# Transformer layer: layer norm, causal attention, and top-two expert feed-forward

A Trainium2 kernel in raw Bass, and a series of changes to it. Each change is traced through the code, then its result is given.

The kernel normalises 16 token tiles, projects them to queries, keys and values, and stores queries and keys to DRAM as three-part bf16 splits. Attention then runs in eight steps of four heads. In each step 48 A units compute scores for the row maximum, and 48 B units, one step behind, recompute scores with the negated maximum added through extra operand rows. The Scalar engine takes exponentials into three `prob` slots, the Pool engine masks the diagonal blocks, and the tensor engine multiplies by the values, with the row sum carried in a column of ones. A top-two gate and a loop over tiles and experts then add the feed-forward part. Each engine has its own instruction stream, and counting semaphores order the engines' accesses to the eight PSUM banks, the operand halves and the staging buffers.

## The inputs

The reference program's inputs, by name, type and shape:

~~~text
L0_attn_x: float32 [2, 1024, 128]
L0_attn_W_Q: float32 [128, 128]
L0_attn_W_K: float32 [128, 128]
L0_attn_W_V: float32 [128, 128]
L0_attn_W_O: float32 [128, 128]
L0_ffn_Wg: float32 [8, 128]
L0_ffn_W1: float32 [8, 352, 128]
L0_ffn_W2: float32 [8, 128, 352]
L0_ffn_W3: float32 [8, 352, 128]
~~~

## The kernel

This version passes the check below.

~~~python
from contextlib import ExitStack
import concourse.bass as bass
from concourse import mybir
ALU = mybir.AluOpType
ACT = mybir.ActivationFunctionType
AX_X = mybir.AxisListType.X
F32 = mybir.dt.float32
BF16 = mybir.dt.bfloat16
U32 = mybir.dt.uint32
P = 128
NEG = -3.0e38
def layer_kernel(nc, x_in, wqkv_in, wo_in, wg_in, w1_in, w3_in, w2_in, out):
    NB, S, D = x_in.shape
    NH = 16
    HD = D // NH
    E = wg_in.shape[1]
    FH = w1_in.shape[1] // E
    FC = -(-FH // P)
    TAIL = FH - (FC - 1) * P
    NT = NB * S // P
    TB = S // P
    G = 4
    NG = NH // G
    ITS = NB * NG
    CH = 512
    SCALE = float(HD) ** -0.5
    TERMS = 6
    KR = TERMS * HD
    Q_PART = [0, 0, 1, 1, 0, 2]
    K_PART = [0, 1, 0, 1, 2, 0]
    A_UNITS = [(i, j, c) for i in range(TB) for j in range(G) for c in range(i * P // CH + 1)]
    NA = len(A_UNITS)
    EARLY = 16
    B_STEPS = [(c, k) for c in range(S // CH) for k in range((c + 1) * CH // P)]
    NS = len(B_STEPS)
    NBU = NS * G
    DIAG = TB
    PSLOTS = 3
    def a_cols(u):
        i, j, c = A_UNITS[u]
        return min((i + 1) * P - c * CH, CH)
    def b_first(n):
        c, k = B_STEPS[n]
        return max(k * P - c * CH, 0)
    with ExitStack() as ctx:
        def sb(name, shape, dt):
            return ctx.enter_context(nc.sbuf_tensor(name, shape, dt))
        def sem(name):
            return ctx.enter_context(nc.semaphore(name))
        q_dram = nc.dram_tensor("q_parts", [NB * NH, KR, S], BF16).ap()
        k_dram = nc.dram_tensor("k_parts", [NB * NH, KR, S], BF16).ap()
        bank = [ctx.enter_context(nc.psum_tensor(f"bank{i}", [P, CH], F32)) for i in range(8)]
        ps_a, ps_b, ps_o, ps_m, ps_t = bank[0:2], bank[2:4], bank[4:6], bank[6], bank[7]
        ps_m16 = ps_m[:, :].bitcast(BF16)
        x = sb("x", [P, NT, D], F32)
        xn = sb("xn", [P, NT, D], F32)
        xnT = sb("xnT", [P, NT * P], F32)
        xh = sb("xh", [P, NT * P], BF16)
        xl = sb("xl", [P, NT * P], BF16)
        stats = sb("stats", [P, NT, 6], F32)
        mv = sb("mv", [P, NT, 2], F32)
        veps = sb("veps", [P, NT], F32)
        sdev = sb("sdev", [P, NT], F32)
        rstd = sb("rstd", [P, NT], F32)
        identf = sb("identf", [P, P], F32)
        identb = sb("identb", [P, P], BF16)
        causal = sb("causal", [P, CH], F32)
        iota8 = sb("iota8", [P, E], F32)
        wqkv = sb("wqkv", [P, 3 * D], F32)
        wo = sb("wo", [P, D], F32)
        wg = sb("wg", [P, E], F32)
        rest = sb("rest", [P, 2, CH], F32)
        vall = sb("vall", [P, ITS, TB, G * HD], F32)
        vw = sb("vw", [P, 2, TB, G, 32], F32)
        qa = sb("qa", [P, 2, 2, S], BF16)
        ka = sb("ka", [P, 2, G, S], BF16)
        qb = sb("qb", [P, 2, 2, S], BF16)
        kb = sb("kb", [P, 2, G, S], BF16)
        junk = sb("junk", [P, 2, CH], BF16)
        mpart = sb("mpart", [P, 2, TB, G, 2], F32)
        nmax = sb("nmax", [P, TB, G], F32)
        nmr = sb("nmr", [P, 2, TB, G], F32)
        mt = sb("mt", [P, TB, G, 3], BF16)
        mrow = sb("mrow", [3 * G, S], BF16)
        prob = sb("prob", [P, PSLOTS, G, CH], F32)
        flat = prob[:, :, :, :].rearrange("p a b c -> p (a b c)").bitcast(BF16)
        part = [[flat[:, (3 * w + i) * NB * S:(3 * w + i + 1) * NB * S] for i in range(3)] for w in range(2)]
        osb = sb("osb", [P, CH], F32)
        rden = sb("rden", [P, 4, G], F32)
        attn = sb("attn", [P, NB, TB, NG, G * HD], F32)
        HP = FC * P
        wst = sb("wst", [P, 2, HP], F32)
        w1p = sb("w1p", [P, 2, E, HP], BF16)
        w3p = sb("w3p", [P, 2, E, HP], BF16)
        w2p = sb("w2p", [P, 2, E, HP], BF16)
        th = sb("th", [P, HP], F32)
        ha = sb("ha", [P, HP], F32)
        hf = sb("hf", [P, HP], F32)
        hh = sb("hh", [P, HP], BF16)
        hl = sb("hl", [P, HP], BF16)
        res = x
        lg = sb("lg", [P, NT, E], F32)
        sc = sb("sc", [P, NT, E], F32)
        r1 = sb("r1", [P, NT], F32)
        r2 = sb("r2", [P, NT], F32)
        top = sb("top", [P, NT, 8], F32)
        topi = sb("topi", [P, NT, 8], U32)
        topf = sb("topf", [P, NT, 8], F32)
        cw = sb("cw", [P, NT, E], F32)
        x_in_sem = sem("x_in")
        wqkv_in_sem = sem("wqkv_in")
        w_in = sem("w_in")
        pool_const = sem("pool_const")
        op_zero = sem("op_zero")
        kb_one = sem("kb_one")
        pad_zero = sem("pad_zero")
        dve = sem("dve_chain")
        veps_ready = sem("veps_ready")
        sdev_ready = sem("sdev_ready")
        xn_ready = sem("xn_ready")
        xT_done = sem("xT_done")
        xnT_ready = sem("xnT_ready")
        xh_ready = sem("xh_ready")
        xl_ready = sem("xl_ready")
        qk_proj = sem("qk_proj")
        hi_ready = sem("hi_ready")
        rest_ready = sem("rest_ready")
        mid_ready = sem("mid_ready")
        lo_ready = sem("lo_ready")
        parts_out = sem("parts_out")
        v_proj = sem("v_proj")
        v_ready = sem("v_ready")
        logits_done = sem("logits_done")
        ex_in = sem("ex_in")
        ex_ready = sem("ex_ready")
        a_loaded = [sem(f"a_loaded{i}") for i in range(2)]
        b_loaded = [sem(f"b_loaded{i}") for i in range(2)]
        m_loaded = sem("m_loaded")
        a_scores = sem("a_scores")
        a_used = sem("a_used")
        max_chain = sem("max_chain")
        mt_ready = sem("mt_ready")
        mT_done = sem("mT_done")
        mrow_ready = sem("mrow_ready")
        b_scores = sem("b_scores")
        exp_done = sem("exp_done")
        masked = sem("masked")
        vw_ready = sem("vw_ready")
        pv_done = sem("pv_done")
        osb_ready = sem("osb_ready")
        oT_done = sem("oT_done")
        rden_ready = sem("rden_ready")
        attn_ready = sem("attn_ready")
        yT_done = sem("yT_done")
        yT_ready = sem("yT_ready")
        y_done = sem("y_done")
        y_added = sem("y_added")
        w_stage = [sem(f"w_stage{i}") for i in range(2)]
        w_hi = sem("w_hi")
        w_lo = sem("w_lo")
        h_done = sem("h_done")
        th_ready = sem("th_ready")
        ha_ready = sem("ha_ready")
        hf_ready = sem("hf_ready")
        hh_ready = sem("hh_ready")
        hl_ready = sem("hl_ready")
        y2_done = sem("y2_done")
        y2_used = sem("y2_used")
        out_done = sem("out_done")
        block = ctx.enter_context(nc.Block())
        W_PIECES = [(k, e) for e in range(E) for k in range(3)]
        def w_areas(k):
            if k < 2:
                return [(slice(0, P), slice(0, FH))]
            return [(slice(0, P), slice(0, (FC - 1) * P)), (slice(0, TAIL), slice((FC - 1) * P, HP))]
        @block.sync
        def _(sp):
            for b in range(NB):
                sp.dma_start(x[:, b * TB:(b + 1) * TB, :],
                             x_in[b].rearrange("(t p) d -> p t d", p=P)).then_inc(x_in_sem, 16)
            sp.dma_start(wqkv[:, :], wqkv_in).then_inc(wqkv_in_sem, 16)
            sp.dma_start(wo[:, :], wo_in).then_inc(w_in, 16)
            sp.dma_start(wg[:, :], wg_in).then_inc(w_in, 16)
            for b in range(NB):
                sp.wait_ge(lo_ready, 4 * (b + 1))
                for w, (dram, order) in enumerate(((q_dram, Q_PART), (k_dram, K_PART))):
                    for r in range(TERMS):
                        sp.dma_start(
                            dram[b * NH:(b + 1) * NH, r * HD:(r + 1) * HD, :],
                            part[w][order[r]][:, b * S:(b + 1) * S]).then_inc(parts_out, 16)
            sp.wait_ge(op_zero, 4)
            sp.wait_ge(kb_one, 2)
            def load(s, dst_q, dst_k, par, done):
                for jj in range(2):
                    sp.dma_start(dst_q[64 * jj:64 * jj + KR, par, :, :],
                                 q_dram[bass.ds(s * G + jj, 2, step=2)].rearrange("a r n -> r a n")).then_inc(done, 16)
                    sp.dma_start(dst_k[64 * jj:64 * jj + KR, par, jj::2, :],
                                 k_dram[bass.ds(s * G + jj, 2, step=2)].rearrange("a r n -> r a n")).then_inc(done, 16)
            def load_a(s, par):
                load(s, qa, ka, par, a_loaded[par])
            def load_b(s, par):
                load(s, qb, kb, par, b_loaded[par])
            def load_m(s, par):
                sp.wait_ge(mrow_ready, s + 1)
                for j in range(G):
                    r = 64 * (j % 2) + KR
                    sp.dma_start(qb[r:r + 3, par, j // 2, :], mrow[3 * j:3 * j + 3, :]).then_inc(m_loaded, 16)
            sp.wait_ge(parts_out, 16 * 2 * TERMS * NB)
            load_a(0, 0)
            def step(s, par, b_free, more):
                if more:
                    if b_free:
                        sp.wait_ge(a_scores, NA * s)
                    load_a(s + 1, 1 - par)
                if b_free:
                    if not (isinstance(s, int) and s == 1):
                        sp.wait_ge(b_scores, NBU * (s - 1))
                load_b(s, par)
                load_m(s, par)
            step(0, 0, False, True)
            step(1, 1, True, True)
            for s in range(2, 8):
                step(s, s % 2, True, s < 7)
            for n, (k, e) in enumerate(W_PIECES):
                if n >= 2:
                    sp.wait_ge(w_lo, n - 1)
                if k < 2:
                    sp.dma_start(wst[:, n % 2, 0:FH],
                                 (w1_in, w3_in)[k][:, e * FH:(e + 1) * FH]).then_inc(w_stage[n % 2], 32)
                else:
                    v = wst[:, n % 2, :].rearrange("p (c d) -> p c d", c=FC)
                    sp.dma_start(v[:, 0:FC - 1, :],
                                 w2_in[e, 0:(FC - 1) * P, :].rearrange("(c p) d -> p c d", p=P)).then_inc(w_stage[n % 2], 16)
                    sp.dma_start(v[0:TAIL, FC - 1, :], w2_in[e, (FC - 1) * P:FH, :]).then_inc(w_stage[n % 2], 16)
            sp.wait_ge(y2_used, NT * E)
            for b in range(NB):
                sp.dma_start(out[b].rearrange("(t p) d -> p t d", p=P),
                             res[:, b * TB:(b + 1) * TB, :]).then_inc(out_done, 16)
            sp.wait_ge(out_done, 16 * NB)
        @block.gpsimd
        def _(pool):
            pool.memset(identf[:, :], 0.0).then_inc(pool_const, 1)
            pool.memset(identb[:, :], 0.0).then_inc(pool_const, 1)
            pool.memset(causal[:, :], 0.0).then_inc(pool_const, 1)
            pool.wait_ge(pool_const, 3)
            pool.affine_select(out=identf[:, :], in_=identf[:, :], compare_op=ALU.not_equal, fill=1.0,
                               base=0, pattern=[[-1, P]], channel_multiplier=1).then_inc(pool_const, 1)
            pool.affine_select(out=identb[:, :], in_=identb[:, :], compare_op=ALU.not_equal, fill=1.0,
                               base=0, pattern=[[-1, P]], channel_multiplier=1).then_inc(pool_const, 1)
            pool.affine_select(out=causal[:, CH - P:CH], in_=causal[:, CH - P:CH], compare_op=ALU.is_ge, fill=NEG,
                               base=0, pattern=[[-1, P]], channel_multiplier=1).then_inc(pool_const, 1)
            pool.iota(iota8[:, :], pattern=[[1, E]], base=0, channel_multiplier=0,
                      allow_small_or_imprecise_dtypes=True).then_inc(pool_const, 1)
            for t in (qa, ka, qb, kb):
                pool.memset(t[:, :, :, :], 0.0).then_inc(op_zero, 1)
            pool.wait_ge(op_zero, 4)
            pool.memset(kb[32:64, :, 0::2, :], 1.0).then_inc(kb_one, 1)
            pool.wait_ge(kb_one, 1)
            pool.memset(kb[96:128, :, 1::2, :], 1.0).then_inc(kb_one, 1)
            pool.wait_ge(kb_one, 2)
            pool.memset(mpart[:, :, :, :, :], NEG).then_inc(pool_const, 1)
            pool.memset(vw[:, :, :, :, :], 0.0).then_inc(pool_const, 1)
            for t in (w1p, w3p):
                pool.memset(t[:, :, :, FH:HP], 0.0).then_inc(pad_zero, 1)
            pool.memset(w2p[:, :, :, (FC - 1) * P:HP], 0.0).then_inc(pad_zero, 1)
            pool.wait_ge(pool_const, 9)
            pool.memset(vw[:, :, :, :, HD:HD + 1], 1.0).then_inc(pool_const, 1)
            for c in range(NT // 4):
                pool.wait_ge(xh_ready, c + 1)
                sl = slice(c * CH, (c + 1) * CH)
                pool.tensor_tensor(xl[:, sl], xnT[:, sl], xh[:, sl], ALU.subtract).then_inc(xl_ready, 1)
            pool.wait_ge(v_ready, NT // 4)
            def vcopy(s, par):
                pool.tensor_copy(vw[:, par, :, :, 0:HD],
                                 vall[:, bass.ds(s, 1), :, :].rearrange("p a k (j d) -> p (a k) j d", j=G)).then_inc(vw_ready, 1)
            def step(s, par, do_a, do_b):
                if do_a:
                    if do_b and not (isinstance(s, int) and s == 1):
                        pool.wait_ge(pv_done, NS * (s - 1))
                    vcopy(s, par)
                if do_b:
                    d = 0
                    for n, (c, k) in enumerate(B_STEPS):
                        if k * P >= c * CH:
                            pool.wait_ge(exp_done, NBU * (s - 1) + G * (n + 1))
                            v = prob[:, n % PSLOTS, :, 0:P]
                            pool.affine_select(out=v, in_=v, compare_op=ALU.is_ge, fill=0.0, base=0,
                                               pattern=[[0, G], [1, P]], channel_multiplier=-1).then_inc(masked, 1)
                            d += 1
            for s in range(9):
                step(s, s % 2, s < 8, s > 0)
        @block.scalar
        def _(act):
            act.wait_ge(veps_ready, 1)
            act.activation(sdev[:, :], veps[:, :], ACT.Sqrt).then_inc(sdev_ready, 1)
            for c in range(NT // 4):
                sl = slice(c * CH, (c + 1) * CH)
                act.wait_ge(xnT_ready, c + 1)
                act.activation(xh[:, sl], xnT[:, sl], ACT.Copy).then_inc(xh_ready, 1)
            for n in range(2 * NT // 4 + 1):
                if n < 2 * NT // 4:
                    w, c = n % 2, n // 2
                    act.wait_ge(qk_proj, n + 1)
                    act.activation(part[w][0][:, c * CH:(c + 1) * CH], ps_b[n % 2][:, :], ACT.Copy).then_inc(hi_ready, 1)
                if n >= 1:
                    w, c = (n - 1) % 2, (n - 1) // 2
                    act.wait_ge(rest_ready, n)
                    act.activation(part[w][1][:, c * CH:(c + 1) * CH], rest[:, (n - 1) % 2, :], ACT.Copy).then_inc(mid_ready, 1)
            act.wait_ge(ex_in, 1)
            act.activation(sc[:, :, :], lg[:, :, :], ACT.Exp).then_inc(ex_ready, 1)
            def o_copy(s, c):
                act.wait_ge(pv_done, NS * (s - 1) + (G if c == 0 else NS))
                if not (isinstance(s, int) and s == 1 and c == 0):
                    act.wait_ge(oT_done, 2 * (s - 1) + c)
                act.activation(osb[:, :], ps_o[c][:, :], ACT.Copy).then_inc(osb_ready, 1)
            def step(s, par, do_a, do_b):
                for n in range(NS):
                    if do_b:
                        N = CH - b_first(n)
                        for j in range(G):
                            u = n * G + j
                            act.wait_ge(b_scores, NBU * (s - 1) + u + 1)
                            if j == 0 and not (isinstance(s, int) and s == 1 and n < PSLOTS):
                                act.wait_ge(pv_done, NS * (s - 1) + n - PSLOTS + 1)
                            act.activation(prob[:, n % PSLOTS, j, 0:N], ps_b[u % 2][:, 0:N],
                                           ACT.Exp, scale=SCALE).then_inc(exp_done, 1)
                        if n == 5:
                            o_copy(s, 0)
                    if do_a and n == 10:
                        act.wait_ge(mT_done, s + 1)
                        if not (isinstance(s, int) and s == 0):
                            act.wait_ge(m_loaded, 64 * s)
                        act.activation(mrow[:, :], ps_m16[0:3 * G, :], ACT.Copy).then_inc(mrow_ready, 1)
                if do_b:
                    o_copy(s, 1)
            for s in range(9):
                step(s, s % 2, s < 8, s > 0)
            act.wait_ge(pad_zero, 3)
            for n, (k, e) in enumerate(W_PIECES):
                act.wait_ge(w_stage[n % 2], 32 * (n // 2 + 1))
                for rows, cols in w_areas(k):
                    last = act.activation((w1p, w3p, w2p)[k][rows, 0, e, cols], wst[rows, n % 2, cols], ACT.Copy)
                last.then_inc(w_hi, 1)
            with act.Fori(0, NT) as t:
                for e in range(E):
                    n = t * E + e
                    act.wait_ge(h_done, n + 1)
                    act.activation(th[:, :], ps_a[0][:, 0:HP], ACT.Tanh, scale=0.5).then_inc(th_ready, 1)
                    act.wait_ge(hf_ready, n + 1)
                    act.activation(hh[:, :], hf[:, :], ACT.Copy).then_inc(hh_ready, 1)
        @block.vector
        def _(v):
            chain = [0]
            def link(ins):
                chain[0] += 1
                ins.then_inc(dve, 1)
                v.wait_ge(dve, chain[0])
            v.wait_ge(x_in_sem, 16 * NB)
            for t in range(NT):
                last = v.bn_stats(stats[:, t, :], x[:, t, :])
            link(last)
            for t in range(NT):
                last = v.bn_aggr(mv[:, t, :], stats[:, t, :])
            link(last)
            v.tensor_scalar(veps[:, :], mv[:, :, 1], 1e-5, None, ALU.add).then_inc(veps_ready, 1)
            v.wait_ge(sdev_ready, 1)
            link(v.reciprocal(rstd[:, :], sdev[:, :]))
            for t in range(NT):
                v.tensor_scalar(xn[:, t, :], x[:, t, :], mv[:, t, 0:1], rstd[:, t:t + 1],
                                ALU.subtract, ALU.mult).then_inc(xn_ready, 1)
            for c in range(NT // 4):
                v.wait_ge(xT_done, c + 1)
                v.tensor_copy(xnT[:, c * CH:(c + 1) * CH], ps_o[c % 2][:, :]).then_inc(xnT_ready, 1)
            for n in range(2 * NT // 4 + 1):
                if n < 2 * NT // 4:
                    w, c = n % 2, n // 2
                    v.wait_ge(hi_ready, n + 1)
                    if n >= 2:
                        v.wait_ge(lo_ready, n - 1)
                    v.tensor_tensor(rest[:, n % 2, :], ps_b[n % 2][:, :], part[w][0][:, c * CH:(c + 1) * CH],
                                    ALU.subtract).then_inc(rest_ready, 1)
                if n >= 1:
                    w, c = (n - 1) % 2, (n - 1) // 2
                    v.wait_ge(mid_ready, n)
                    v.tensor_tensor(part[w][2][:, c * CH:(c + 1) * CH], rest[:, (n - 1) % 2, :],
                                    part[w][1][:, c * CH:(c + 1) * CH], ALU.subtract).then_inc(lo_ready, 1)
            for c in range(NT // 4):
                v.wait_ge(v_proj, c + 1)
                b, k0 = c // 2, 4 * (c % 2)
                src = ps_a[c % 2][:, :].rearrange("p (k g d) -> p k g d", k=4, g=NG)
                dst = vall[:, b * NG:(b + 1) * NG, k0:k0 + 4, :].rearrange("p g k d -> p k g d")
                v.tensor_copy(dst, src).then_inc(v_ready, 1)
            v.wait_ge(logits_done, 1)
            lps = ps_m[:, 0:NT * E].rearrange("p (t e) -> p t e", e=E)
            link(v.tensor_reduce(r1[:, :], lps, AX_X, ALU.max))
            def rows(a):
                return a.rearrange("p (t o) -> p t o", o=1).to_broadcast([P, NT, E])
            v.tensor_tensor(lg[:, :, :], lps, rows(r1[:, :]), ALU.subtract).then_inc(ex_in, 1)
            v.wait_ge(ex_ready, 1)
            link(v.tensor_reduce(r1[:, :], sc[:, :, :], AX_X, ALU.add))
            link(v.reciprocal(r2[:, :], r1[:, :]))
            link(v.tensor_tensor(lg[:, :, :], sc[:, :, :], rows(r2[:, :]), ALU.mult))
            for t in range(NT):
                last = v.max(top[:, t, :], lg[:, t, :])
            link(last)
            for t in range(NT):
                last = v.max_index(topi[:, t, :], top[:, t, :], lg[:, t, :])
            link(last)
            link(v.tensor_copy(topf[:, :, :], topi[:, :, :]))
            link(v.tensor_tensor(r1[:, :], top[:, :, 0], top[:, :, 1], ALU.add))
            link(v.tensor_scalar(r1[:, :], r1[:, :], 1e-20, None, ALU.add))
            link(v.reciprocal(r1[:, :], r1[:, :]))
            iob = iota8[:, :].rearrange("p (o e) -> p o e", o=1).to_broadcast([P, NT, E])
            for k in range(2):
                link(v.tensor_tensor(r2[:, :], top[:, :, k], r1[:, :], ALU.mult))
                dst = cw if k == 0 else sc
                link(v.tensor_tensor(lg[:, :, :], iob, rows(topf[:, :, k]), ALU.is_equal))
                link(v.tensor_tensor(dst[:, :, :], lg[:, :, :], rows(r2[:, :]), ALU.mult))
            link(v.tensor_tensor(cw[:, :, :], cw[:, :, :], sc[:, :, :], ALU.add))
            v.wait_ge(pool_const, 10)
            def row_max(s, par, u):
                i, j, c = A_UNITS[u]
                N = a_cols(u)
                v.wait_ge(a_scores, NA * s + u + 1)
                dst = mpart[:, par, i, j, c:c + 1]
                if (i + 1) * P <= c * CH + CH:
                    v.tensor_tensor_reduce(junk[:, u % 2, 0:N], ps_a[u % 2][:, 0:N], causal[:, CH - N:CH], 1.0, NEG,
                                           ALU.add, ALU.max, dst).then_inc(a_used, 1)
                else:
                    v.tensor_reduce(dst, ps_a[u % 2][:, 0:N], AX_X, ALU.max).then_inc(a_used, 1)
            def split_max(s, par):
                v.wait_ge(a_used, NA * (s + 1))
                if not (isinstance(s, int) and s == 0):
                    v.wait_ge(mT_done, s)
                v.tensor_reduce(nmax[:, :, :], mpart[:, par, :, :, :], AX_X, ALU.max, negate=True).then_inc(max_chain, 1)
                v.wait_ge(max_chain, 5 * s + 1)
                v.tensor_copy(mt[:, :, :, 0], nmax[:, :, :]).then_inc(max_chain, 1)
                v.wait_ge(max_chain, 5 * s + 2)
                v.tensor_tensor(nmr[:, 0, :, :], nmax[:, :, :], mt[:, :, :, 0], ALU.subtract).then_inc(max_chain, 1)
                v.wait_ge(max_chain, 5 * s + 3)
                v.tensor_copy(mt[:, :, :, 1], nmr[:, 0, :, :]).then_inc(max_chain, 1)
                v.wait_ge(max_chain, 5 * s + 4)
                v.tensor_tensor(nmr[:, 1, :, :], nmr[:, 0, :, :], mt[:, :, :, 1], ALU.subtract).then_inc(max_chain, 1)
                v.wait_ge(max_chain, 5 * s + 5)
                v.tensor_copy(mt[:, :, :, 2], nmr[:, 1, :, :]).then_inc(mt_ready, 1)
            def normalise(s, c):
                v.wait_ge(oT_done, 2 * (s - 1) + c + 1)
                o = ps_t[:, :].rearrange("p (t j d) -> p t j d", t=4, j=G)
                v.reciprocal(rden[:, :, :], o[:, :, :, HD]).then_inc(rden_ready, 1)
                v.wait_ge(rden_ready, 2 * (s - 1) + c + 1)
                dst = attn[:, bass.ds((s - 1) // NG, 1), 4 * c:4 * c + 4, bass.ds((s - 1) % NG, 1), :]
                v.tensor_tensor(dst.rearrange("p a t g (j d) -> p (a t g) j d", j=G), o[:, :, :, 0:HD],
                                rden[:, :, :].rearrange("p t (j o) -> p t j o", o=1).to_broadcast([P, 4, G, HD]),
                                ALU.mult).then_inc(attn_ready, 1)
            def step(s, par, do_a, more, do_b):
                order = list(range(EARLY, NA)) if do_a else []
                for n in range(NS):
                    if n < 9:
                        for u in order[4 * n - n // 2:4 * (n + 1) - (n + 1) // 2] if n < 8 else order[28:]:
                            row_max(s, par, u)
                    elif more:
                        for u in range(EARLY * (n - 9) // 3, EARLY * (n - 8) // 3):
                            row_max(s + 1, 1 - par, u)
                    if n == 8 and do_a:
                        split_max(s, par)
                    if n == 8 and do_b:
                        normalise(s, 0)
                if do_b:
                    normalise(s, 1)
            for u in range(EARLY):
                row_max(0, 0, u)
            for s in range(9):
                step(s, s % 2, s < 8, s < 7, s > 0)
            yT = prob[:, 0, :, 0:P]
            for c in range(NT // 4):
                v.wait_ge(yT_done, c + 1)
                if c >= 1:
                    v.wait_ge(y_done, c)
                v.tensor_copy(yT, ps_a[c % 2][:, :].rearrange("p (t d) -> p t d", t=4)).then_inc(yT_ready, 1)
                v.wait_ge(y_done, c + 1)
                v.tensor_tensor(res[:, 4 * c:4 * c + 4, :], ps_b[c % 2][:, :].rearrange("p (t d) -> p t d", t=4),
                                x[:, 4 * c:4 * c + 4, :], ALU.add).then_inc(y_added, 1)
            v.wait_ge(y_added, NT // 4)
            for n, (k, e) in enumerate(W_PIECES):
                dst = (w1p, w3p, w2p)[k]
                v.wait_ge(w_hi, n + 1)
                for rows, cols in w_areas(k):
                    last = v.tensor_tensor(dst[rows, 1, e, cols], wst[rows, n % 2, cols], dst[rows, 0, e, cols], ALU.subtract)
                last.then_inc(w_lo, 1)
            with v.Fori(0, NT) as t:
                for e in range(E):
                    n = t * E + e
                    v.wait_ge(th_ready, n + 1)
                    v.scalar_tensor_tensor(out=ha[:, :], in0=th[:, :], scalar=1.0, in1=ps_a[0][:, 0:HP],
                                           op0=ALU.add, op1=ALU.mult).then_inc(ha_ready, 1)
                    v.wait_ge(ha_ready, n + 1)
                    v.scalar_tensor_tensor(out=hf[:, :], in0=ha[:, :], scalar=0.5, in1=ps_a[1][:, 0:HP],
                                           op0=ALU.mult, op1=ALU.mult).then_inc(hf_ready, 1)
                    v.wait_ge(hh_ready, n + 1)
                    v.tensor_tensor(hl[:, :], hf[:, :], hh[:, :], ALU.subtract).then_inc(hl_ready, 1)
                    v.wait_ge(y2_done, n + 1)
                    rt = res[:, bass.ds(t, 1), :].rearrange("p a d -> p (a d)")
                    v.scalar_tensor_tensor(out=rt, in0=ps_b[0][:, 0:D], scalar=cw[:, bass.ds(t, 1), e], in1=rt,
                                           op0=ALU.mult, op1=ALU.add).then_inc(y2_used, 1)
        @block.tensor
        def _(pe):
            pe.wait_ge(pool_const, 7)
            for t in range(NT):
                c = t // 4
                pe.wait_ge(xn_ready, t + 1)
                if c >= 2 and t % 4 == 0:
                    pe.wait_ge(xnT_ready, c - 1)
                last = pe.transpose(ps_o[c % 2][:, (t % 4) * P:(t % 4 + 1) * P], xn[:, t, :], identf[:, :])
                if t % 4 == 3:
                    last.then_inc(xT_done, 1)
            pe.wait_ge(wqkv_in_sem, 16)
            for n in range(2 * NT // 4):
                w, c = n % 2, n // 2
                pe.wait_ge(xnT_ready, c + 1)
                if n >= 2:
                    pe.wait_ge(rest_ready, n - 1)
                pe.matmul(ps_b[n % 2][:, :], wqkv[:, w * D:(w + 1) * D], xnT[:, c * CH:(c + 1) * CH],
                          start=True, stop=True).then_inc(qk_proj, 1)
            for t in range(NT):
                c = t // 4
                if c >= 2 and t % 4 == 0:
                    pe.wait_ge(v_ready, c - 1)
                last = pe.matmul(ps_a[c % 2][:, (t % 4) * P:(t % 4 + 1) * P], xnT[:, t * P:(t + 1) * P],
                                 wqkv[:, 2 * D:3 * D], start=True, stop=True)
                if t % 4 == 3:
                    last.then_inc(v_proj, 1)
            pe.wait_ge(w_in, 32)
            for t in range(NT):
                last = pe.matmul(ps_m[:, t * E:(t + 1) * E], xnT[:, t * P:(t + 1) * P], wg[:, :], start=True, stop=True)
            last.then_inc(logits_done, 1)
            pe.wait_ge(v_ready, NT // 4)
            pe.wait_ge(rest_ready, 2 * NT // 4)
            pe.wait_ge(ex_in, 1)
            def a_unit(s, par, u):
                i, j, c = A_UNITS[u]
                N = a_cols(u)
                if u == 0:
                    pe.wait_ge(a_loaded[par], 64 * (s // 2 + 1) if isinstance(s, int) else 32 * (s - par) + 64)
                if not (isinstance(s, int) and s == 0 and u < 2):
                    pe.wait_ge(a_used, NA * s + u - 1)
                pe.matmul(ps_a[u % 2][:, 0:N], qa[:, par, j // 2, i * P:(i + 1) * P],
                          ka[:, par, j, c * CH:c * CH + N], start=True, stop=True).then_inc(a_scores, 1)
            def b_unit(s, par, u):
                n, j = u // G, u % G
                c, k = B_STEPS[n]
                q0 = b_first(n)
                if u == 0:
                    pe.wait_ge(b_loaded[par], 64 * (s // 2 + 1) if isinstance(s, int) else 32 * (s - par) + 64)
                    pe.wait_ge(m_loaded, 64 * (s + 1))
                if not (isinstance(s, int) and s == 0 and u < 2):
                    pe.wait_ge(exp_done, NBU * s + u - 1)
                pe.matmul(ps_b[u % 2][:, 0:CH - q0], kb[:, par, j, k * P:(k + 1) * P],
                          qb[:, par, j // 2, c * CH + q0:(c + 1) * CH], start=True, stop=True).then_inc(b_scores, 1)
            def pv(s, par, n):
                c, k = B_STEPS[n]
                q0 = b_first(n)
                pe.wait_ge(exp_done, NBU * s + G * (n + 1))
                if k * P >= c * CH:
                    pe.wait_ge(masked, DIAG * s + (k + 1))
                if n == 0:
                    pe.wait_ge(vw_ready, s + 1)
                if k == 0 and not (isinstance(s, int) and s == 0):
                    pe.wait_ge(osb_ready, 2 * s + c - 1)
                for j in range(G):
                    last = pe.matmul(ps_o[c][32 * j:32 * j + 32, q0:CH], vw[:, par, k, j, :],
                                     prob[:, n % PSLOTS, j, 0:CH - q0], start=(k == 0),
                                     stop=(k == (c + 1) * CH // P - 1), skip_group_check=True)
                last.then_inc(pv_done, 1)
            def o_turn(s, c):
                pe.wait_ge(osb_ready, 2 * s + c + 1)
                if not (isinstance(s, int) and s == 0 and c == 0):
                    pe.wait_ge(attn_ready, 2 * s + c)
                for t in range(4):
                    last = pe.transpose(ps_t[:, t * P:(t + 1) * P], osb[:, t * P:(t + 1) * P], identf[:, :])
                last.then_inc(oT_done, 1)
            def m_turn(s):
                pe.wait_ge(mt_ready, s + 1)
                if not (isinstance(s, int) and s == 0):
                    pe.wait_ge(mrow_ready, s)
                for i in range(TB):
                    last = pe.transpose(ps_m16[0:3 * G, i * P:(i + 1) * P],
                                        mt[:, i, :, :].rearrange("p j r -> p (j r)"), identb[:, :])
                last.then_inc(mT_done, 1)
            def step(s, par, do_a, more, do_b):
                order = list(range(EARLY, NA)) if do_a else []
                for n in range(NS):
                    if n < 9:
                        mine = [(s, par, u) for u in (order[4 * n - n // 2:4 * (n + 1) - (n + 1) // 2] if n < 8 else order[28:])]
                    elif more:
                        mine = [(s + 1, 1 - par, u) for u in range(EARLY * (n - 9) // 3, EARLY * (n - 8) // 3)]
                    else:
                        mine = []
                    for j in range(G):
                        if do_b:
                            b_unit(s - 1, 1 - par, n * G + j)
                        if mine:
                            a_unit(*mine.pop(0))
                    for m in mine:
                        a_unit(*m)
                    if n == 10 and do_a:
                        m_turn(s)
                    if do_b and n >= 1:
                        pv(s - 1, 1 - par, n - 1)
                    if do_b and n == 7:
                        o_turn(s - 1, 0)
                if do_b:
                    pv(s - 1, 1 - par, NS - 1)
                    o_turn(s - 1, 1)
            for u in range(EARLY):
                a_unit(0, 0, u)
            for s in range(9):
                step(s, s % 2, s < 8, s < 7, s > 0)
            for c in range(NT // 4):
                b, t0 = c // 2, 4 * (c % 2)
                pe.wait_ge(attn_ready, 2 * ITS)
                pe.wait_ge(a_used, NA * ITS)
                if c >= 2:
                    pe.wait_ge(yT_ready, c - 1)
                    pe.wait_ge(y_added, c - 1)
                for t in range(4):
                    last = pe.transpose(ps_a[c % 2][:, t * P:(t + 1) * P], attn[:, b, t0 + t, :, :].rearrange("p g d -> p (g d)"), identf[:, :])
                last.then_inc(yT_done, 1)
                pe.wait_ge(yT_ready, c + 1)
                for t in range(4):
                    last = pe.matmul(ps_b[c % 2][:, t * P:(t + 1) * P], prob[:, 0, t, 0:P], wo[:, :],
                                     start=True, stop=True)
                last.then_inc(y_done, 1)
            pe.wait_ge(y_added, NT // 4)
            pe.wait_ge(w_lo, 3 * E)
            pe.wait_ge(w_hi, 3 * E)
            pe.wait_ge(xl_ready, NT // 4)
            PASSES = ((0, 0), (1, 0), (0, 1))
            def expert(n, t, e, first):
                if not first:
                    pe.wait_ge(hf_ready, n)
                xs = [a[:, bass.ds(t * P, P)] for a in (xh, xl)]
                for wp, dst in ((w1p, ps_a[0]), (w3p, ps_a[1])):
                    for f in range(FC):
                        for i, (a, b) in enumerate(PASSES):
                            last = pe.matmul(dst[:, f * P:(f + 1) * P], wp[:, a, e, f * P:(f + 1) * P], xs[b],
                                             start=(i == 0), stop=(i == 2))
                last.then_inc(h_done, 1)
                pe.wait_ge(hl_ready, n + 1)
                if not first:
                    pe.wait_ge(y2_used, n)
                for i, (a, b) in enumerate(PASSES):
                    for f in range(FC):
                        last = pe.matmul(ps_b[0][:, 0:D], (hh, hl)[b][:, f * P:(f + 1) * P], w2p[:, a, e, f * P:(f + 1) * P],
                                         start=(i == 0 and f == 0), stop=(i == 2 and f == FC - 1))
                last.then_inc(y2_done, 1)
            for e in range(E):
                expert(e, 0, e, e == 0)
            with pe.Fori(1, NT) as t:
                for e in range(E):
                    expert(t * E + e, t, e, False)
def kernel(**inputs):
    import numpy as _np
    import concourse.bacc as _bacc
    from concourse import mybir as _mybir
    from concourse.bass_utils import run_bass_kernel_spmd as _run
    a = {n: _np.asarray(v) for n, v in inputs.items()}
    E, F, D = a["L0_ffn_W1"].shape
    host = {
        "x": a["L0_attn_x"],
        "wqkv": _np.concatenate([a["L0_attn_W_Q"].T, a["L0_attn_W_K"].T, a["L0_attn_W_V"].T], axis=1),
        "wo": a["L0_attn_W_O"].T,
        "wg": a["L0_ffn_Wg"].T,
        "w1": a["L0_ffn_W1"].reshape(E * F, D).T,
        "w3": a["L0_ffn_W3"].reshape(E * F, D).T,
        "w2": a["L0_ffn_W2"].transpose(0, 2, 1),
    }
    nc = _bacc.Bacc("TRN2", target_bir_lowering=False, num_devices=1)
    arrays, args = {}, []
    for name, v in host.items():
        v = _np.ascontiguousarray(v)
        arrays[f"in_{name}_dram"] = v
        args.append(nc.dram_tensor(f"in_{name}_dram", v.shape, _mybir.dt.from_np(v.dtype), kind="ExternalInput").ap())
    args.append(nc.dram_tensor("out_0_dram", a["L0_attn_x"].shape, _mybir.dt.float32, kind="ExternalOutput").ap())
    layer_kernel(nc, *args)
    r = _run(nc, [arrays], core_ids=[0])
    return r.results[0]["out_0_dram"]
~~~

## The check

Each version is built for the chip and then run in the instruction-level simulator with its race detector on. The run must end, and the outputs must be finite and agree with the reference within bounds. A version can fail by a data race (a PSUM bank conflict among them), a semaphore race, a deadlock, NaN or inf, wrong values, a read of memory that it has not written, or a refusal by the build. The simulator fills memory that was never written with NaN and refuses most reads of bytes that still belong to an earlier tile.

## Change 1, to the kernel above

~~~diff
--- before.py
+++ after.py
@@ -375,8 +375,6 @@
                 if n < 2 * NT // 4:
                     w, c = n % 2, n // 2
                     v.wait_ge(hi_ready, n + 1)
-                    if n >= 2:
-                        v.wait_ge(lo_ready, n - 1)
                     v.tensor_tensor(rest[:, n % 2, :], ps_b[n % 2][:, :], part[w][0][:, c * CH:(c + 1) * CH],
                                     ALU.subtract).then_inc(rest_ready, 1)
                 if n >= 1:
~~~

The change removes the Vector engine's wait on `lo_ready` before the subtraction that writes `rest[:, n % 2, :]`. Two things are to be checked: whether the subtraction into `part[w][2]` one round back has finished reading that half of `rest` before it is overwritten, and whether the Scalar engine's copy into `part[w][1]` from the same half is ordered before the write by the remaining waits.

Round `n` of the Vector loop writes `rest[:, n % 2, :]`, then reads `rest[:, (n - 1) % 2, :]` into `part[w][2]`. For half 0 the Vector order is: write in round 0, write of half 1 in round 1, read of half 0 in round 1, write of half 0 in round 2. That last write now stands behind `v.wait_ge(hi_ready, n + 1)` alone, with value 3. The third `hi_ready` comes from a Scalar copy that waited for `qk_proj` 3, and that matmul waited for `rest_ready` 1, which is the write of round 0. The read is two Vector instructions later and signals `lo_ready`, so its completion is outside the chain. The overwrite of `rest` is a data race.

The Scalar copy of half 0 is covered: in round 1 the Vector engine passed `v.wait_ge(mid_ready, n)` with value 1.

The stale data that the Trainium skill measures between unsynchronised Vector instructions is for a read after a write. Here a write follows a read on a strict FIFO queue, so it is the detector's rule that is broken.

Verdict: it fails with a data race.

Result: the version failed with a data race.

~~~text
RaceCondition: Single-core race (core 0)
WRITE(rest) without proper synchronization with prior op READ(rest) which is DVE instruction #57, but this WRITE is only synchronized with DVE instructions through #55.
Prior Instruction I-1604 : DVE TensorTensor wait:S[mid_ready]>=1 out=[dt.bfloat16@prob_set+4096:[[12288, 128], [1, 512]]] in=[dt.float32@rest_set:[[1024, 128], [1, 512]], dt.bfloat16@prob_set+2048:[[12288, 128], [1, 512]]] op=AluOpType.subtract  update:S[lo_ready]++1
Current Instruction I-1606 : DVE TensorTensor wait:S[hi_ready]>=3 out=[dt.float32@rest_set:[[1024, 128], [1, 512]]] in=[dt.float32@bank2_set:[[512, 128], [1, 512]], dt.bfloat16@prob_set+512:[[12288, 128], [1, 512]]] op=AluOpType.subtract  update:S[rest_ready]++1
~~~

## Change 2, to the kernel above

~~~diff
--- before.py
+++ after.py
@@ -167,6 +167,7 @@
         y2_done = sem("y2_done")
         y2_used = sem("y2_used")
         out_done = sem("out_done")
+        nc.disable_value_cache = True
         block = ctx.enter_context(nc.Block())
         W_PIECES = [(k, e) for e in range(E) for k in range(3)]
         def w_areas(k):
@@ -206,21 +207,21 @@
                     r = 64 * (j % 2) + KR
                     sp.dma_start(qb[r:r + 3, par, j // 2, :], mrow[3 * j:3 * j + 3, :]).then_inc(m_loaded, 16)
             sp.wait_ge(parts_out, 16 * 2 * TERMS * NB)
-            load_a(0, 0)
-            def step(s, par, b_free, more):
-                if more:
-                    if b_free:
-                        sp.wait_ge(a_scores, NA * s)
-                    load_a(s + 1, 1 - par)
-                if b_free:
-                    if not (isinstance(s, int) and s == 1):
-                        sp.wait_ge(b_scores, NBU * (s - 1))
+            def step(s, par):
+                if not (isinstance(s, int) and s < 2):
+                    sp.wait_ge(a_scores, NA * (s - 1))
+                load_a(s, par)
+                if not (isinstance(s, int) and s == 0):
+                    load_m(s - 1, 1 - par)
+                if not (isinstance(s, int) and s < 2):
+                    sp.wait_ge(b_scores, NBU * (s - 1))
                 load_b(s, par)
-                load_m(s, par)
-            step(0, 0, False, True)
-            step(1, 1, True, True)
-            for s in range(2, 8):
-                step(s, s % 2, True, s < 7)
+            step(0, 0)
+            step(1, 1)
+            with sp.Fori(1, ITS // 2) as i:
+                step(2 * i, 0)
+                step(2 * i + 1, 1)
+            load_m(ITS - 1, 1)
             for n, (k, e) in enumerate(W_PIECES):
                 if n >= 2:
                     sp.wait_ge(w_lo, n - 1)
~~~

The change sets `nc.disable_value_cache`, reorders the sync engine's loads within `step`, and runs the later steps in `sp.Fori`, leaving the other engines' steps unrolled. Two things are to be checked: whether `load_a` for each step is reached before the `EARLY` units need it, with no cycle through `load_m` and `load_b`, and whether the loop's register-valued waits and DRAM indices build and equal the unrolled ones.

The sync engine now issues loads in the order a0, b0, a1, m0, b1, a2, m1, b2 and onward. The `EARLY` units of step `s` run at `n` = 9 to 11 of step `s - 1`, and `m_turn(s - 1)` comes at `n == 10`, behind the first of them. `load_m(s - 1)` waits for that turn through `mrow_ready`, and `load_a(s)` stands ahead of it. `load_a(s)` needs `NA * (s - 1)` scores, the 48 units of each step up to `s - 2`. Ahead of it, `load_b(s - 1)` needs B units up to step `s - 3` and `load_m(s - 2)` needs `m_turn(s - 2)`. The tensor engine issues all of these before `n` = 9 of step `s - 1`, so no circle closes.

`ITS // 2` is 4, so `i` runs 1 to 3 and `s` 2 to 7, with constant `par`. A register `s` is no `int`, so each guarded wait is emitted, with values 48 to 288. `bass.ds(s * G + jj, 2, step=2)` has constant length and step and ends at row 31 of 32. With `nc.disable_value_cache` each expression is formed where it is used. `load_m(ITS - 1, 1)` completes `m_loaded` at 512.

Verdict: it passes the check.

Result: the version passed the check.

## Change 3, to the kernel above

~~~diff
--- before.py
+++ after.py
@@ -30,7 +30,10 @@
     K_PART = [0, 1, 0, 1, 2, 0]
     A_UNITS = [(i, j, c) for i in range(TB) for j in range(G) for c in range(i * P // CH + 1)]
     NA = len(A_UNITS)
-    EARLY = 16
+    A_SLOTS = 9
+    a_slots = [[] for _ in range(12)]
+    for u, (i, j, c) in enumerate(A_UNITS):
+        a_slots[u * A_SLOTS // NA].append(u)
     B_STEPS = [(c, k) for c in range(S // CH) for k in range((c + 1) * CH // P)]
     NS = len(B_STEPS)
     NBU = NS * G
@@ -113,6 +116,8 @@
         pool_const = sem("pool_const")
         op_zero = sem("op_zero")
         kb_one = sem("kb_one")
+        pool_passed = sem("pool_passed")
+        dve_passed = sem("dve_passed")
         pad_zero = sem("pad_zero")
         dve = sem("dve_chain")
         veps_ready = sem("veps_ready")
@@ -283,12 +288,17 @@
                     for n, (c, k) in enumerate(B_STEPS):
                         if k * P >= c * CH:
                             pool.wait_ge(exp_done, NBU * (s - 1) + G * (n + 1))
+                            pool.sem_inc(pool_passed, 1)
                             v = prob[:, n % PSLOTS, :, 0:P]
                             pool.affine_select(out=v, in_=v, compare_op=ALU.is_ge, fill=0.0, base=0,
                                                pattern=[[0, G], [1, P]], channel_multiplier=-1).then_inc(masked, 1)
                             d += 1
-            for s in range(9):
-                step(s, s % 2, s < 8, s > 0)
+            step(0, 0, True, False)
+            step(1, 1, True, True)
+            with pool.Fori(1, ITS // 2) as i:
+                step(2 * i, 0, True, True)
+                step(2 * i + 1, 1, True, True)
+            step(ITS, 0, False, True)
         @block.scalar
         def _(act):
             act.wait_ge(veps_ready, 1)
@@ -333,8 +343,12 @@
                         act.activation(mrow[:, :], ps_m16[0:3 * G, :], ACT.Copy).then_inc(mrow_ready, 1)
                 if do_b:
                     o_copy(s, 1)
-            for s in range(9):
-                step(s, s % 2, s < 8, s > 0)
+            step(0, 0, True, False)
+            step(1, 1, True, True)
+            with act.Fori(1, ITS // 2) as i:
+                step(2 * i, 0, True, True)
+                step(2 * i + 1, 1, True, True)
+            step(ITS, 0, False, True)
             act.wait_ge(pad_zero, 3)
             for n, (k, e) in enumerate(W_PIECES):
                 act.wait_ge(w_stage[n % 2], 32 * (n // 2 + 1))
@@ -424,6 +438,7 @@
                 v.wait_ge(a_scores, NA * s + u + 1)
                 dst = mpart[:, par, i, j, c:c + 1]
                 if (i + 1) * P <= c * CH + CH:
+                    v.sem_inc(dve_passed, 1)
                     v.tensor_tensor_reduce(junk[:, u % 2, 0:N], ps_a[u % 2][:, 0:N], causal[:, CH - N:CH], 1.0, NEG,
                                            ALU.add, ALU.max, dst).then_inc(a_used, 1)
                 else:
@@ -452,25 +467,23 @@
                 v.tensor_tensor(dst.rearrange("p a t g (j d) -> p (a t g) j d", j=G), o[:, :, :, 0:HD],
                                 rden[:, :, :].rearrange("p t (j o) -> p t j o", o=1).to_broadcast([P, 4, G, HD]),
                                 ALU.mult).then_inc(attn_ready, 1)
-            def step(s, par, do_a, more, do_b):
-                order = list(range(EARLY, NA)) if do_a else []
+            def step(s, par, do_a, do_b):
                 for n in range(NS):
-                    if n < 9:
-                        for u in order[4 * n - n // 2:4 * (n + 1) - (n + 1) // 2] if n < 8 else order[28:]:
+                    if do_a:
+                        for u in a_slots[n]:
                             row_max(s, par, u)
-                    elif more:
-                        for u in range(EARLY * (n - 9) // 3, EARLY * (n - 8) // 3):
-                            row_max(s + 1, 1 - par, u)
                     if n == 8 and do_a:
                         split_max(s, par)
                     if n == 8 and do_b:
                         normalise(s, 0)
                 if do_b:
                     normalise(s, 1)
-            for u in range(EARLY):
-                row_max(0, 0, u)
-            for s in range(9):
-                step(s, s % 2, s < 8, s < 7, s > 0)
+            step(0, 0, True, False)
+            step(1, 1, True, True)
+            with v.Fori(1, ITS // 2) as i:
+                step(2 * i, 0, True, True)
+                step(2 * i + 1, 1, True, True)
+            step(ITS, 0, False, True)
             yT = prob[:, 0, :, 0:P]
             for c in range(NT // 4):
                 v.wait_ge(yT_done, c + 1)
@@ -586,15 +599,9 @@
                     last = pe.transpose(ps_m16[0:3 * G, i * P:(i + 1) * P],
                                         mt[:, i, :, :].rearrange("p j r -> p (j r)"), identb[:, :])
                 last.then_inc(mT_done, 1)
-            def step(s, par, do_a, more, do_b):
-                order = list(range(EARLY, NA)) if do_a else []
+            def step(s, par, do_a, do_b):
                 for n in range(NS):
-                    if n < 9:
-                        mine = [(s, par, u) for u in (order[4 * n - n // 2:4 * (n + 1) - (n + 1) // 2] if n < 8 else order[28:])]
-                    elif more:
-                        mine = [(s + 1, 1 - par, u) for u in range(EARLY * (n - 9) // 3, EARLY * (n - 8) // 3)]
-                    else:
-                        mine = []
+                    mine = [(s, par, u) for u in a_slots[n]] if do_a else []
                     for j in range(G):
                         if do_b:
                             b_unit(s - 1, 1 - par, n * G + j)
@@ -611,10 +618,12 @@
                 if do_b:
                     pv(s - 1, 1 - par, NS - 1)
                     o_turn(s - 1, 1)
-            for u in range(EARLY):
-                a_unit(0, 0, u)
-            for s in range(9):
-                step(s, s % 2, s < 8, s < 7, s > 0)
+            step(0, 0, True, False)
+            step(1, 1, True, True)
+            with pe.Fori(1, ITS // 2) as i:
+                step(2 * i, 0, True, True)
+                step(2 * i + 1, 1, True, True)
+            step(ITS, 0, False, True)
             for c in range(NT // 4):
                 b, t0 = c // 2, 4 * (c % 2)
                 pe.wait_ge(attn_ready, 2 * ITS)
~~~

The change puts the attention steps of four engines into `Fori` loops, spreads the A units over nine slots in place of `EARLY`, and adds `sem_inc` on `pool_passed` and `dve_passed`. Two things are to be checked: whether the register-valued waits and the `attn` indices in `normalise` build and match the unrolled values, and whether `a_unit` and `row_max` keep one order that ends before `split_max`.

In the loops `i` runs 1 to 3, so `s` takes 2 to 7. For a register `s` the load wait is `32 * (s - par) + 64`: 128 for steps 2 and 3, equal to `64 * (s // 2 + 1)`. `b_unit` receives `s - 1` and `1 - par`, which for `s` = 2 gives 64, again equal. The `isinstance` guards skip waits only in steps 0 and 1, which stay integers. In `normalise`, `s - 1` runs 1 to 6, so `(s - 1) // NG` gives 0 or 1 and `(s - 1) % NG` gives 1, 2, 3, 0, 1, 2, all inside `attn`. The two `sem_inc` lines only raise counts between a wait and its instruction.

`u * A_SLOTS // NA` never falls as `u` grows and ends at 47 * 9 // 48 = 8. The slots hold 6, 5, 5, 6, 5, 5, 6, 5 and 5 units, 48 in all. The tensor engine pops them from the front and `row_max` walks the same lists. Unit `u` waits for `a_used` at `NA * s + u - 1`, which frees its bank. Slot 8 is emptied at `n` = 8 before `split_max`, and `m_turn` follows at `n == 10`.

Verdict: it passes the check.

Result: the version passed the check.

## Change 4, on top of change 3

~~~diff
--- before.py
+++ after.py
@@ -172,6 +172,7 @@
         y2_done = sem("y2_done")
         y2_used = sem("y2_used")
         out_done = sem("out_done")
+        nc.disable_value_cache = True
         block = ctx.enter_context(nc.Block())
         W_PIECES = [(k, e) for e in range(E) for k in range(3)]
         def w_areas(k):
@@ -211,21 +212,21 @@
                     r = 64 * (j % 2) + KR
                     sp.dma_start(qb[r:r + 3, par, j // 2, :], mrow[3 * j:3 * j + 3, :]).then_inc(m_loaded, 16)
             sp.wait_ge(parts_out, 16 * 2 * TERMS * NB)
-            load_a(0, 0)
-            def step(s, par, b_free, more):
-                if more:
-                    if b_free:
-                        sp.wait_ge(a_scores, NA * s)
-                    load_a(s + 1, 1 - par)
-                if b_free:
-                    if not (isinstance(s, int) and s == 1):
-                        sp.wait_ge(b_scores, NBU * (s - 1))
+            def step(s, par):
+                if not (isinstance(s, int) and s < 2):
+                    sp.wait_ge(a_scores, NA * (s - 1))
+                load_a(s, par)
+                if not (isinstance(s, int) and s == 0):
+                    load_m(s - 1, 1 - par)
+                if not (isinstance(s, int) and s < 2):
+                    sp.wait_ge(b_scores, NBU * (s - 1))
                 load_b(s, par)
-                load_m(s, par)
-            step(0, 0, False, True)
-            step(1, 1, True, True)
-            for s in range(2, 8):
-                step(s, s % 2, True, s < 7)
+            step(0, 0)
+            step(1, 1)
+            with sp.Fori(1, ITS // 2) as i:
+                step(2 * i, 0)
+                step(2 * i + 1, 1)
+            load_m(ITS - 1, 1)
             for n, (k, e) in enumerate(W_PIECES):
                 if n >= 2:
                     sp.wait_ge(w_lo, n - 1)
~~~

The change sets `nc.disable_value_cache`, moves `load_m` for the previous step between `load_a` and `load_b`, and runs the sync engine's later steps in `sp.Fori`. Two things are to be checked: whether the waits on `a_scores` and `b_scores` cover the last readers of each half of `qa`, `ka`, `qb` and `kb`, and whether the loop's register-valued waits and DRAM indices build and name the intended step.

`load_a(s, par)` overwrites the half of `qa` and `ka` that step `s - 2` read. Its wait is `NA * (s - 1)`, 48 units for each of steps 0 to `s - 2`, and `a_scores` rises on the matmuls that read these halves. `load_b` waits for `NBU * (s - 1)`, again all 48 B units of steps 0 to `s - 2`. `load_m(s - 1, 1 - par)` writes rows 48 to 50 and 112 to 114 of the other `qb` half, last read by step `s - 3`; the sync engine passed `NBU * (s - 2)` one step earlier. `load_m(s - 1)` waits for `m_turn(s - 1)`, whose step uses only `load_a(s - 1)`, `load_b(s - 2)` and `load_m(s - 2)`, all issued before it, so the order has no circle.

The loop gives `s` = 2 to 7 with `par` a constant 0 or 1. With the value cache off, each wait and index is formed from `i` where it stands. `bass.ds(s * G + jj, 2, step=2)` names heads `4s + jj` and `4s + jj + 2`, at most 31 of 32. `load_m(ITS - 1, 1)` serves step 7, half 1.

Verdict: it passes the check.

Result: the version passed the check.
